# A change to a kernel

A Trainium2 kernel in raw Bass. Each change is traced through the code before it is run; then its result is given, and at the end why.

## The inputs

From the reference program:

~~~python
kernel_name = 'mk_adaln_d2_jaxref_r8_111f4b'
~~~

The reference program's inputs, by name, type and shape:

~~~text
L0_attn_x: float32 [8, 512, 128]
L0_attn_w_qkv: float32 [128, 384]
L0_attn_b_qkv: float32 [384]
L0_attn_w_proj: float32 [128, 128]
L0_attn_b_proj: float32 [128]
L0_ffn_W1: float32 [8, 256, 128]
L0_ffn_b1: float32 [8, 256]
L0_ffn_W2: float32 [8, 128, 256]
L0_ffn_b2: float32 [8, 128]
L0_ffn_Wg: float32 [8, 128]
L0_ffn_bg: float32 [8]
L0_c: float32 [8, 128]
L0_wmod: float32 [128, 768]
L1_attn_Wq: float32 [128, 768]
L1_attn_Wk: float32 [128, 768]
L1_attn_Wv: float32 [128, 1536]
L1_attn_Wg: float32 [128, 1536]
L1_attn_Wo: float32 [1536, 128]
L1_attn_conv_q: float32 [768, 4]
L1_attn_conv_k: float32 [768, 4]
L1_attn_conv_v: float32 [1536, 4]
L1_attn_Wgk: float32 [128, 12]
L1_attn_Wb: float32 [128, 12]
L1_attn_b_b: float32 [12]
L1_attn_A_log: float32 [12]
L1_attn_dt_bias: float32 [12]
L1_attn_g_norm_weight: float32 [128]
L1_ffn_router_w: float32 [128, 8]
L1_ffn_w1: float32 [128, 512]
L1_ffn_b1: float32 [512]
L1_ffn_w2: float32 [512, 128]
L1_ffn_b2: float32 [128]
L1_c: float32 [8, 128]
L1_wmod: float32 [128, 768]
~~~

## The kernel

This version passes the check below. Parts that the changes do not touch are left out, as marked.

~~~python
from contextlib import ExitStack
import concourse.bass as bass
from concourse import mybir
F32 = mybir.dt.float32
BF16 = mybir.dt.bfloat16
U32 = mybir.dt.uint32
ALU = mybir.AluOpType
ACT = mybir.ActivationFunctionType
AX = mybir.AxisListType
P = 128
MASKED = -1.0e30
ENTER, LEAVE = (0, 3), 4
EXP_LN = "natural_log_exp_and_others"
IN_ROW = {
# ... lines 15 to 23 left out
    "dt_ready": 12, "g_ps": 12, "gd_ready": 12, "qk2_ps": 12, "pt_ready": 12,
    "bm_ready": 6, "dt_scaled": 6, "pt_scaled": 12, "b_out": 512, "b_in": 64, "t_ready": 4, "t_out": 64, "t_in": 512, "x_zero": 1, "lv_ps": 64, "lv_16": 24,
    "lv_sb": 40, "ks_ps": 12, "r_ready": 12, "qs_ps": 12, "qse_ready": 12, "yd_ps": 12, "dl_ready": 12, "pd_ps": 12,
    "o_ready": 12, "su_ps": 6, "sd_ready": 3, "s_ready": 7, "gt_ps": 12, "gate_ready": 12, "osq_ready": 6,
    "ot_ready": 4, "of_ready": 4, "on_ready": 3, "og_ready": 3, "og_ps": 12, "ogt_ready": 12, "wo_ps": 4,
    "wo_done": 4, "rt_ps": 1, "rt_d": 1, "rt_e": 1, "rt_ready": 1, "f_ps": 4, "f_sb": 4, "f2_ps": 1,
}
def at(b, signal, k, ahead=0):
    return b * IN_ROW[signal.name] + ahead * IN_ROW[signal.name] + k
def wide(ap, shape):
    return ap.unsqueeze(len(ap.shape)).to_broadcast(shape)
def adaln_two_layers(nc, L0_attn_x, L0_attn_w_qkv, L0_attn_b_qkv, L0_attn_w_proj, L0_attn_b_proj, L0_ffn_W1, L0_ffn_b1,
# ... lines 36 to 40 left out
    NT = T // P
# ... lines 42 to 49 left out
    NG, GH = 3, 4
# ... lines 51 to 63 left out
    with ExitStack() as ctx:
# ... lines 65 to 68 left out
        banks = ctx.enter_context(nc.psum_tensor("bank", [P, 8 * 512], F32))
        PS = [banks[:, 512 * i:512 * (i + 1)] for i in range(8)]
# ... lines 71 to 161 left out
        def gate(c):
# ... lines 163 to 222 left out
        pool_pro, dve_pro, act_pro = [ctx.enter_context(nc.semaphore(n)) for n in ("pool_pro", "dve_pro", "act_pro")]
        x_in, w_in, wc_in, gates_in = sig("x_in"), sig("w_in"), sig("wc_in"), sig("gates_in")
        v_pads = sig("v_pads")
        b2_gated, bp_gated, x_biased, lg_go = sig("b2_gated"), sig("bp_gated"), sig("x_biased"), sig("lg_go")
        xin_free, x_done, out_sent = sig("xin_free"), sig("x_done"), sig("out_sent")
        ln_var, ln_rstd, ln_xn, ln_ps, h_ready = [sig(n) for n in ("ln_var", "ln_rstd", "ln_xn", "ln_ps", "h_ready")]
        dve_step, act_step = sig("dve_step"), sig("act_step")
        qk_ps, qk_f, qk_parts, rest_made, v_ps, v_ready = [sig(n) for n in (
            "qk_ps", "qk_f", "qk_parts", "rest_made", "v_ps", "v_ready")]
        stacks_in = [sig("stacks_in_low"), sig("stacks_in_high")]
        parts_out = [sig("parts_out_q"), sig("parts_out_k")]
        s_ps, s_max, m_parts, m_ps, m_sb, m_out = [sig(n) for n in (
            "s_ps", "s_max", "m_parts", "m_ps", "m_sb", "m_out")]
        m_in = [sig("m_in_0"), sig("m_in_1")]
        st_ps, p_ready, pv_ps, y_sb, yt_ps, y_norm, y2_ps, y2_sb, proj_ps = [sig(n) for n in (
            "st_ps", "p_ready", "pv_ps", "y_sb", "yt_ps", "y_norm", "y2_ps", "y2_sb", "proj_ps")]
        lg_ps, top_d, top_e, comb_ready, ct_ps, ct_sb, b2_ps, hid_ps, hid_sb, moe_ps, moe_acc = [sig(n) for n in (
            "lg_ps", "top_d", "top_e", "comb_ready", "ct_ps", "ct_sb", "b2_ps", "hid_ps", "hid_sb", "moe_ps", "moe_acc")]
        gb_ps, gb_z, gb_e, gk_ready = [sig(n) for n in ("gb_ps", "gb_z", "gb_e", "gk_ready")]
        z_ps, tap0, taps, taps_added, qkv_t, vt_ps, v_tok, vd_ps, vd_ready = [sig(n) for n in (
            "z_ps", "tap0", "taps", "taps_added", "qkv_t", "vt_ps", "v_tok", "vd_ps", "vd_ready")]
        gm_ready, small_ps, kt_ps, qt_ps, dec_ready, k_sq, q_sq = [sig(n) for n in (
            "gm_ready", "small_ps", "kt_ps", "qt_ps", "dec_ready", "k_sq", "q_sq")]
        k_ss, q_ss, k_norm, q_norm, beta_ready, v_scaled, kd_ready = [sig(n) for n in (
            "k_ss", "q_ss", "k_norm", "q_norm", "beta_ready", "v_scaled", "kd_ready")]
        lower_ps = sig("lower_ps")
        l_ps, dt_ready, g_ps, gd_ready, qk2_ps, pt_ready, bm_ready = [sig(n) for n in (
            "l_ps", "dt_ready", "g_ps", "gd_ready", "qk2_ps", "pt_ready", "bm_ready")]
        dt_scaled, pt_scaled = sig("dt_scaled"), sig("pt_scaled")
        b_out, b_in, t_ready, t_out, t_in = [sig(n) for n in ("b_out", "b_in", "t_ready", "t_out", "t_in")]
        x_zero, lv_ps, lv_16, lv_sb, lv_go = [sig(n) for n in ("x_zero", "lv_ps", "lv_16", "lv_sb", "lv_go")]
        ks_ps, r_ready, qs_ps, qse_ready, yd_ps, dl_ready, pd_ps, o_ready, su_ps, sd_ready, s_ready = [sig(n) for n in (
            "ks_ps", "r_ready", "qs_ps", "qse_ready", "yd_ps", "dl_ready", "pd_ps", "o_ready", "su_ps", "sd_ready", "s_ready")]
        gt_ps, gate_ready, osq_ready, ot_ready, of_ready, on_ready, og_ready, og_ps, ogt_ready, wo_ps, wo_done = [
            sig(n) for n in ("gt_ps", "gate_ready", "osq_ready", "ot_ready", "of_ready", "on_ready", "og_ready", "og_ps",
                             "ogt_ready", "wo_ps", "wo_done")]
        rt_ps, rt_d, rt_e, rt_ready, f_ps, f_sb, f2_ps = [sig(n) for n in (
            "rt_ps", "rt_d", "rt_e", "rt_ready", "f_ps", "f_sb", "f2_ps")]
        ln_bank = PS[0]
        qk_banks, v_bank = PS[0:2], PS[2]
        y2_bank, proj_bank = PS[4], PS[5]
        max_banks, y_bank, yt_bank = [PS[0], PS[7]], PS[5], PS[7]
        HALF = [(t, range(h, h + n)) for t, n in enumerate((8, 4, 2, 2)) for h in range(0, HG, n)]
        NU = len(HALF)
        UNITS = [(t, range(hs.start + HG * i, hs.stop + HG * i)) for i in range(2) for t, hs in HALF]
        def unit_banks(u):
            return [(1, 3), (3, 5)][u % 2] if u < NU else [(3, 5), (6, 8)][(u - NU) % 2]
        def unit_scores(u):
            t, hs = UNITS[u]
            a, z = unit_banks(u)
            per_bank = len(hs) // 2
            pair = banks[:, 512 * a:512 * z].rearrange("p (i w) -> p i w", i=2)
            return pair[:, :, 0:per_bank * (t + 1) * P].rearrange("p i (h w) -> p i h w", h=per_bank)
        def score_t_bank(h, i):
            return PS[(3, 4, 6)[i] if h >= HG and h % 2 == 0 else i]
        logit_bank, comb_bank, b2_bank = PS[1], PS[0], PS[1]
        rt_bank = PS[0]
        def hid_bank(n):
            return PS[2 + n % 4]
        def moe_bank(e):
            return PS[6 + e % 2]
        gb_bank = PS[1]
        LEAD_TILES = NQK + 3
        def z_slot(n):
            return n if n < LEAD_TILES else n + 1
        def z_bank(n):
            return PS[2 + z_slot(n) % 3]
        def vd_slot(c):
            return [None, LEAD_TILES, NCT + 1, NCT + 2][c]
        def vd_bank(c):
            return PS[2 + vd_slot(c) % 3] if c else PS[6]
        def vt_bank(i):
            return PS[6 + i % 2]
        dec_bank, few_banks = PS[5], [PS[0], PS[1], PS[5]]
        def k_banks(c):
            return [PS[6:8], few_banks, PS[2:4], PS[2:4]][c]
        def q_banks(c):
            return PS[0:2] if c else PS[6:8]
        def l_banks(c):
            return few_banks if c < 2 else PS[2:5]
# ... lines 303 to 315 stand in the diff
            return PS[6 + j % 2]
        f2_bank = PS[5]
        Z_LEAD = 3
        act_stops = [NQK, NQK + 4, NCT]
        tap_stops = [LEAD_TILES, LEAD_TILES + 1, NCT]
        add_stops = [LEAD_TILES, LEAD_TILES + 1, NCT]
        def lots(stops):
            return [range(a, z) for a, z in zip([0] + stops, stops)]
        pe_stages = [("conv", 0), ("keys", 0), ("direct", 1), ("queries", 0), ("gram", 0), ("tile", 15), ("tile", 16), ("attend", 0),
                     ("tokens", 12), ("tile", 17), ("tokens", 13), ("tile", 18), ("tokens", 14), ("tile", 19), ("keys", 1), ("direct", 2),
                     ("queries", 1), ("mask", 1), ("tokens", 15), ("gram", 1), ("tokens", 16), ("direct", 3), ("attend", 1),
                     ("tokens", 17), ("tokens", 18), ("tokens", 19)]
        pe_stages += [("levels", 0), ("keys", 2), ("queries", 2), ("key_part", 0), ("mask", 2), ("unknowns", 0), ("query_part", 0),
                      ("outputs", 0), ("gate_first", 0), ("gram", 2), ("attend", 2), ("gate", 0)]
        pe_stages += [("levels", 1), ("keys", 3), ("queries", 3), ("key_part", 1), ("mask", 3), ("unknowns", 1), ("query_part", 1),
                      ("outputs", 1), ("turn_out", 0), ("gram", 3), ("project", 0), ("attend", 3), ("gate_first", 1)]
        pe_stages += [("levels", 2), ("key_part", 2), ("query_part", 2), ("unknowns", 2),
                      ("outputs", 2), ("turn_out", 1)]
        pe_stages += [("levels", 3), ("enter_norm", 1), ("gate", 3), ("enter_qkv", 1),
                      ("key_part", 3), ("query_part", 3), ("unknowns", 3), ("outputs", 3),
                      ("turn_out", 2), ("project", 2), ("turn_out", 3), ("project", 3)]
        act_stages = [("conv", 0), ("keys", 0), ("mask", 0), ("key_scale", 0), ("queries", 0), ("conv", 1),
                      ("keys", 1), ("queries", 1), ("key_scale", 1), ("mask", 1), ("conv", 2), ("query_scale", 0), ("query_scale", 1)]
        act_stages += [("levels", 0), ("keys", 2), ("queries", 2), ("mask", 2),
# ... lines 340 to 346 stand in the diff
        dve_stages = [("conv", 0), ("keys", 0), ("key_scale", 0), ("gram", 0), ("queries", 0), ("conv", 1), ("attend", 0), ("conv", 2),
                      ("keys", 1), ("subst", 0), ("queries", 1), ("key_scale", 1), ("gram", 1), ("attend", 1)]
# ... lines 349 to 356 stand in the diff
        pool_stages += [("levels", 0), ("scale_v", 0), ("decay_state", 0), ("scale_queries", 0), ("scale_v", 1), ("scale_decays", 2),
                        ("scale_queries", 1), ("gate_keys", 2), ("mask", 3), ("scale_v", 2), ("rms", 0)]
        pool_stages += [("decay_state", 1), ("scale_decays", 3), ("rms", 1), ("gate_keys", 3), ("scale_v", 3)]
        pool_stages += [("decay_state", 2), ("rms", 2), ("enter_qkv", 1), ("enter_q", 1), ("enter_k", 1)]
        const_loads = [
            (wproj[:, :], L0_attn_w_proj),
            (wo[:, :, :], L1_attn_Wo.rearrange("(h v) n -> v h n", h=HD)), (wgate[:, :], L1_attn_Wg),
            (w1[:, :], L1_ffn_w1), (w2[:, :, :], L1_ffn_w2.rearrange("(j p) n -> p j n", p=P)),
            (wgb[:, 0:HD], L1_attn_Wgk), (wgb[:, HD:2 * HD], L1_attn_Wb),
            (router0[:, :], L0_ffn_Wg.rearrange("e d -> d e")), (router1[:, :], L1_ffn_router_w),
            (conv[:, 0:NP, :], L1_attn_conv_q.rearrange("(n p) k -> p n k", p=P)),
            (conv[:, NP:NQK, :], L1_attn_conv_k.rearrange("(n p) k -> p n k", p=P)),
            (conv[:, NQK:NCV, :], L1_attn_conv_v.rearrange("(n p) k -> p n k", p=P)),
            (dt_bias[:, :], L1_attn_dt_bias.partition_broadcast(P)),
            (neg_a[:, :], L1_attn_A_log.partition_broadcast(P)),
            (beta_bias[:, :], L1_attn_b_b.partition_broadcast(P)),
            (gnorm[:, :], L1_attn_g_norm_weight.rearrange("(v a) -> v a", a=1)),
            (b1e[:, :].rearrange("p (e j) -> p e j", j=HT), L0_ffn_b1.rearrange("e (j p) -> p e j", p=P)),
            (b2e[:, :], L0_ffn_b2), (b1f[:, :], L1_ffn_b1.rearrange("(j p) -> p j", p=P)),
            (bproj[:, :], L0_attn_b_proj.partition_broadcast(P)), (b2f[:, :], L1_ffn_b2.partition_broadcast(P)),
            (bgate[:, :], L0_ffn_bg.partition_broadcast(P)),
        ]
        c_t = small[:, 0:2 * NB].rearrange("p (l b) -> p l b", l=2)
        w1raw = arena[:, 0:NE * HT * P].rearrange("p (n m) -> p n m", m=P)
        w2raw = arena[:, NE * HT * P:2 * NE * HT * P].rearrange("p (n m) -> p n m", m=P)
        wmod = arena[:, 2 * NE * HT * P:2 * NE * HT * P + 12 * D].rearrange("p (l j d) -> p l j d", l=2, j=6)
        g_rows = y32[0:NB, 0, :]
        g_tmp = y32[0:NB, 1, :]
        o = 14 * HW - 4 * 10 * P
        tap_rows = arena[:, o:o + 4 * VD * DV]
        wv_raw = arena[:, o + 4 * VD * DV:o + 4 * VD * DV + 2 * HD * DV].rearrange("p (i n) -> p i n", i=2)
        zero_src = arena[:, 5632:7424].bitcast(BF16)
        one_src = arena[0:PARTS * 8, 8192:8704].bitcast(BF16)
        const_loads += [
            (tap_rows, L1_attn_conv_v[(HD - VD) * DV:HD * DV, :].rearrange("n k -> (n k)").partition_broadcast(P)),
            (wv_raw[:, 0, :], L1_attn_Wv),
            (w1raw.rearrange("p (e j) d -> p e j d", j=HT), L0_ffn_W1.rearrange("e (j p) d -> p e j d", p=P)),
            (w2raw.rearrange("p (e j) m -> p e j m", j=HT), L0_ffn_W2.rearrange("e o (j m) -> o e j m", m=P)),
        ]
        first_loads = [
            (c_t[:, 0, :], L0_c.rearrange("b d -> d b")), (c_t[:, 1, :], L1_c.rearrange("b d -> d b")),
            (wmod[:, 0], L0_wmod.rearrange("p (j d) -> p j d", j=6)), (wmod[:, 1], L1_wmod.rearrange("p (j d) -> p j d", j=6)),
            (wqkv[:, :], L0_attn_w_qkv), (bqk[:, :], L0_attn_b_qkv[0:2 * D].rearrange("(s m) -> m s", s=2)),
            (bv[:, :], L0_attn_b_qkv[2 * D:3 * D].partition_broadcast(P)),
        ]
        FIRST_LOADS, CONSTS = 16 * len(first_loads), 16 * len(const_loads)
        NW = NE * HT
        ctx.enter_context(nc.allow_non_contiguous_dma("small constants, and blocks that change partitions"))
        block = ctx.enter_context(nc.Block())
        @block.tensor
        def _(pe):
            mm, tr = nc.tensor.matmul, nc.tensor.transpose
            pe.wait_ge(first_in, FIRST_LOADS)
            pe.wait_ge(silu_c, 1)
            pe.wait_ge(masks_made, 1)
            for i, (l, j) in enumerate([(l, j) for l in range(2) for j in (0, 1, 3, 4)]):
                mm(PS[0][:, i * NB:(i + 1) * NB], wmod[:, l, j, :], c_t[:, l, :], start=True, stop=True)
            for l in range(2):
                last = mm(PS[1][0:NB, l * 2 * D:(l + 1) * 2 * D].rearrange("b (j d) -> b j d", j=2), c_t[:, l, :],
                          wmod[:, l, 2::3, :], start=True, stop=True)
            last.then_inc(prologue_ps, 1)
            def keep_warm(bank, n):
                for _ in range(n):
                    mm(PS[bank][:, :], ident_bf[:, :], mask_k[:, :, :].rearrange("p h w -> p (h w)"), start=True, stop=True)
            def transpose_norm(b, k):
                pe.wait_ge(ln_xn, at(b, ln_xn, k + 1))
                for t in range(NT):
                    last = tr(ln_bank[:, t * P:(t + 1) * P], xn[:, t, :], ident[:, :])
                last.then_inc(ln_ps, 1)
            def enter_norm(b, ahead):
                transpose_norm(b, ENTER[ahead])
            def enter_qkv(b, ahead):
                pe.wait_ge(h_ready, at(b, h_ready, ENTER[ahead] + 1))
                if ahead:
                    pe.wait_ge(gate_ready, at(b, gate_ready, NG * (NT - 1)))
                for i in range(2):
                    mm(qk_banks[i][:, :], wqkv[:, i * D:(i + 1) * D], h_0, start=True, stop=True).then_inc(qk_ps, 1)
                for t in range(NT):
                    last = mm(v_bank[:, t * D:(t + 1) * D], h_0[:, t * P:(t + 1) * P], wqkv[:, 2 * D:3 * D], start=True, stop=True)
                last.then_inc(v_ps, 1)
            def scores(b, ahead, u):
# ... lines 438 to 441 left out
                elif u == NU:
                    pe.wait_ge(stacks_in[1], at(b, stacks_in[1], 32, ahead))
                    pe.wait_ge(s_max, at(b, s_max, NU - 1, ahead))
                elif u != 1 and u != NU + 1:
# ... lines 446 to 448 left out
                for i in range(2):
                    ps = PS[unit_banks(u)[0] + i][:, 0:per_bank * e].rearrange("p (h w) -> p h w", h=per_bank)
# ... lines 451 to 462 left out
            for i in range(2 * NW):
# ... lines 464 to 467 left out
                last = tr(PS[2 + n % 6][:, i % 4 * P:(i % 4 + 1) * P], raw[:, i % NW, :], ident[:, :])
# ... lines 469 to 474 left out
            with pe.Fori(0, NB) as b:
                lowers = [0]
                def layer_norm(k):
                    bank, n = {1: (7, 22), 2: (5, 24), LEAVE: (7, 2)}[k]
                    keep_warm(bank, n)
                    transpose_norm(b, k)
                    keep_warm(bank, 4)
# ... lines 482 to 485 left out
                def scores_t(h):
                    if h % HG == 0:
                        pe.wait_ge(m_in[h // HG], at(b, m_in[h // HG], 16))
                    for i, lot in enumerate(([0], [1], [2, 3])):
# ... lines 490 to 492 left out
                        elif h == HG:
                            pe.wait_ge(s_max, at(b, s_max, 2 * NU))
                        elif h:
# ... lines 496 to 531 left out
                keep_warm(1, 4)
# ... lines 533 to 610 left out
                def to_tokens(n):
# ... lines 612 to 616 left out
                    elif i >= 2:
# ... lines 618 to 628 left out
                def slot_free(m):
                    if m == LEAD_TILES + 3:
                        pe.wait_ge(vd_ready, at(b, vd_ready, 2))
                    elif m >= 3:
# ... lines 633 to 646 left out
                def convolve(i):
                    for n in range(LEAD_TILES):
                        if n == Z_LEAD:
                            decays()
                        elif n == 2 * Z_LEAD:
                            mask(0)
                        tile(n)
                        if n in (7, 8, 9):
                            direct_tap(0, n - 7)
                        elif n == 10:
                            direct_tap(0, 3).then_inc(vd_ps, 1)
                def to_rows(c, first, done, banks):
                    for i, lot in enumerate((range(0, 4), range(4, NP))):
                        if first == 0 and c < 2:
                            pe.wait_ge(k_sq, at(b, k_sq, 2 * c + i + 1))
                        for j in lot:
                            last = tr(banks[i][:, j % 4 * P:(j % 4 + 1) * P], qk_t[:, first + j, c * P:(c + 1) * P], ident[:, :])
                        last.then_inc(done, 1)
                def keys(c):
                    if c == 0:
                        keep_warm(7, 6)
                        pe.wait_ge(qkv_t, at(b, qkv_t, NQK))
                        pe.wait_ge(vd_ready, at(b, vd_ready, 1))
                    elif c == 1:
                        pe.wait_ge(pt_ready, at(b, pt_ready, NG))
                    elif c > 2:
                        pe.wait_ge(gate_ready, at(b, gate_ready, NG * (c - 2)))
                    to_rows(c, NP, kt_ps, k_banks(c))
                def queries(c):
                    if c == 1:
                        pe.wait_ge(pt_ready, at(b, pt_ready, NG))
                    to_rows(c, 0, qt_ps, q_banks(c))
                def mask(c):
                    pe.wait_ge(gm_ready, at(b, gm_ready, c + 1))
                    for g in range(NG):
                        if c == 0 and g == 0:
                            pe.wait_ge(dec_ready, at(b, dec_ready, 1))
                        elif c == 1 and g == 0:
                            pe.wait_ge(q_sq, at(b, q_sq, 2 * (c + 1)))
                        elif g == 0:
                            pe.wait_ge(k_sq, at(b, k_sq, 2 * (c + 1)))
                        ps = l_banks(c)[g]
                        mm(ps[:, :], later[:, :], gm[:, GH * g:GH * (g + 1), :].rearrange("p h w -> p (h w)"), start=True, stop=False)
                        mm(ps[:, :], ident_bf[:, :], mask_k[:, :, :].rearrange("p h w -> p (h w)"), start=False, stop=True).then_inc(l_ps, 1)
                def key_row(g, j):
                    h = range(HD)[HS[g]][j]
                    return h, slice(DK * (h % 2), DK * (h % 2) + DK)
                def key_products(c, banks, with_first, done, ready):
                    sl = slice(c * P, (c + 1) * P)
                    for n, (g, j) in enumerate(BY_ROWS):
                        if n == FIRST[g]:
                            ready(g)
                        if n == LOWER_FROM:
                            pe.wait_ge(lower_ps, lower())
                        h, rows = key_row(g, j)
                        last = mm(banks[g][:, j * P:(j + 1) * P], qk_t[rows, NP + h // 2, sl], qk_t[rows, with_first + h // 2, sl],
                                  start=True, stop=True)
                        if n == UPPER_DONE:
                            last.then_inc(lower_ps, 1)
                        if n == LAST[g]:
                            last.then_inc(done, 1)
                def gram(c):
                    if c < 2:
                        pe.wait_ge(dt_ready, at(b, dt_ready, NG * (c + 1)))
                    else:
                        pe.wait_ge(o_ready, at(b, o_ready, NG * (c - 1)))
                    key_products(c, g_banks(c), NP, g_ps, lambda g: None)
                def attend(c):
                    def multiplied(g):
                        if c < 2:
                            pe.wait_ge(gd_ready, at(b, gd_ready, NG * c + g + 1))
                    key_products(c, qk2_banks(c), 0, qk2_ps, multiplied)
                def levels(c):
                    n16, nsb = L_16 * c, L_SB * c
                    pe.wait_ge(t_in, at(b, t_in, 16 * NBK * (c + 1)))
                    if c >= 2:
                        pe.wait_ge(gd_ready, at(b, gd_ready, NG * (c + 1)))
                    if c == 0:
                        pe.wait_ge(vd_ready, at(b, vd_ready, NT))
                    if c + 1 < NT:
                        pe.wait_ge(gd_ready, at(b, gd_ready, NG * (c + 2)))
                        pe.wait_ge(pt_ready, at(b, pt_ready, NG * (c + 2)))
                    else:
                        pe.wait_ge(o_ready, at(b, o_ready, NG * c))
# ... lines 731 to 739 stand in the diff
                            gate_group(2, (4, 6, 7).index(s))
                        for g in range(NL):
                            if s == 1:
                                pe.wait_ge(lv_16, at(b, lv_16, n16 + g + 1))
                            elif s == 3:
                                pe.wait_ge(lv_16, at(b, lv_16, n16 + 2 * NL + g + 1))
                            elif s == 4:
                                pe.wait_ge(lv_sb, at(b, lv_sb, nsb + g + 1))
                            elif s == 6:
                                pe.wait_ge(lv_sb, at(b, lv_sb, nsb + NL + g + 1))
                            elif s == 7:
                                pe.wait_ge(lv_sb, at(b, lv_sb, nsb + 3 * NL + g + 1))
                            if s != 2 and s != 5:
                                pe.sem_inc(lv_go, 1)
                            ps = level_bank(s, g)
                            for j in range(LH):
                                h = LH * g + j
                                o = j * DK
                                if s == 6:
                                    last = mm(ps[DK:P, o:o + DK], bms[c % 2][0:DK, h, DK:P], tw[0:DK, h, :], start=True, stop=True)
                                    continue
                                if s == 7:
                                    last = mm(ps[0:DK, o:o + DK], u64[DK:P, h, :], xw[DK:P, h, DK:P], start=True, stop=True)
                                    continue
                                for q in (0, DK) if s != 4 else (0,):
                                    r = slice(q, q + DK)
                                    up, low = slice(q, q + 32), slice(q + 32, q + DK)
                                    if s == 0:
                                        out_at, lhs, rhs = ps[r, o:o + DK], bms[c % 2][r, h, r], t16[r, h, :]
                                    elif s == 1:
                                        out_at, lhs, rhs = ps[r, o:o + DK], ub[r, h, :], x16[r, h, :]
                                    elif s == 2:
                                        out_at, lhs, rhs = ps[r, o:o + DK], x16[r, h, :], ub[r, h, :]
                                    elif s == 3:
                                        out_at, lhs, rhs = ps[low, o:o + 32], bms[c % 2][up, h, low], tw[up, h, 0:32]
                                    elif s == 4:
                                        out_at, lhs, rhs = ps[low, o:o + 32], xw[low, h, low], u32[low, h, :]
                                    else:
                                        out_at, lhs, rhs = ps[up, o + 32:o + DK], u32[low, h, :], xw[low, h, low]
                                    last = mm(out_at, lhs, rhs, start=True, stop=True)
                            last.then_inc(lv_ps, 1)
                def gate_first(c):
# ... lines 782 to 787 stand in the diff
                        pe.wait_ge(gd_ready, at(b, gd_ready, NG * (c + 3)))
                        gate_group(c, 2)
                    else:
                        pe.wait_ge(lv_sb, at(b, lv_sb, L_SB * NT))
                        gate_group(c, 0)
                        gate_group(c, 1)
                        pe.wait_ge(wo_done, at(b, wo_done, 2))
                        gate_group(c, 2)
                def gate_group(c, g):
                    mm(gate_banks(c)[g][:, :], h_t[:, c * P:(c + 1) * P], wgate[:, g * 512:(g + 1) * 512], start=True, stop=True).then_inc(gt_ps, 1)
                def state_products(c, first, done, banks):
                    sl = slice(c * P, (c + 1) * P)
                    for n, (g, j) in enumerate(BY_ROWS):
                        if n == LOWER_FROM:
                            pe.wait_ge(lower_ps, lower())
                        h, rows = key_row(g, j)
                        last = mm(banks[g][:, j * P:(j + 1) * P], qk_t[rows, first + h // 2, sl], state[rows, h // 2, :], start=True, stop=True)
                        if n == UPPER_DONE:
                            last.then_inc(lower_ps, 1)
                        if n == LAST[g]:
                            last.then_inc(done, 1)
                def key_part(c):
                    pe.wait_ge(s_ready, at(b, s_ready, 2 * c + 1))
                    if c + 1 == NT:
                        pe.wait_ge(h_ready, at(b, h_ready, ENTER[1] + 1))
                    pe.wait_ge(lv_sb, at(b, lv_sb, L_SB * (c + 1)))
                    if c == 0:
# ... lines 815 to 822 stand in the diff
                        pe.wait_ge(q_sq, at(b, q_sq, 2 * (c + 3)))
                        pe.wait_ge(dt_ready, at(b, dt_ready, NG * (c + 3)))
                    elif c + 1 == NT:
                        pe.wait_ge(qk_f, at(b, qk_f, 2, 1))
                        pe.wait_ge(v_ready, at(b, v_ready, 1, 1))
                    state_products(c, 0, qs_ps, low_banks)
                def unknowns(c):
                    for g in range(NG):
                        if g == 0 and c == 0:
                            pe.wait_ge(x_zero, at(b, x_zero, 1))
# ... lines 833 to 838 stand in the diff
                        last.then_inc(yd_ps, 1)
                def outputs(c):
                    if c + 1 < NT:
                        pe.wait_ge(kd_ready, at(b, kd_ready, c + 1))
                        for i, lot in enumerate((range(0, 4), range(4, NP))):
                            pe.wait_ge(dl_ready, at(b, dl_ready, NG * c + (2 if i == 0 else 3)))
                            ps = su_banks[i]
                            for n in lot:
                                for s in range(2):
                                    last = mm(ps[DK * s:DK * (s + 1), n % 4 * DV:(n % 4 + 1) * DV], kd[:, c % 2, 2 * n + s, :],
                                              dl[:, 2 * n + s, :], start=True, stop=True)
                            last.then_inc(su_ps, 1)
                    if c < 2:
                        pe.wait_ge(pt_scaled, at(b, pt_scaled, 6 * (c + 1)))
                    for g in range(NG):
                        if c + 1 == NT:
                            pe.wait_ge(dl_ready, at(b, dl_ready, NG * c + g + 1))
                        pe.wait_ge(qse_ready, at(b, qse_ready, NG * c + g + 1))
                        ps = low_banks[g]
                        for j, h in enumerate(range(HD)[HS[g]]):
                            last = mm(ps[:, j * P:(j + 1) * P], pt[:, c % 2, h, :], dl[:, h, :], start=True, stop=True)
                        last.then_inc(pd_ps, 1)
                def turn_out(c):
                    if c + 1 < NT:
                        pe.wait_ge(og_ready, at(b, og_ready, c + 1))
                    for g in range(NG):
                        if c + 1 == NT:
                            pe.wait_ge(on_ready, at(b, on_ready, g + 1))
                        if g == 0 and c + 2 < NT:
                            pe.wait_ge(s_ready, at(b, s_ready, 2 * c + 5))
                        ps = og_banks[g]
                        for j in range(GH):
                            last = tr(ps[:, j * P:(j + 1) * P], og[:, GH * g + j, :], ident[:, :])
                        last.then_inc(og_ps, 1)
                def project(c, lot=range(HD)):
                    ps = wo_bank(c)
                    if lot.start == 0:
                        pe.wait_ge(ogt_ready, at(b, ogt_ready, NG * (c + 1)))
                    for h in lot:
                        last = mm(ps[:, 0:D], ogt[:, h, :], wo[:, h, :], start=(h == 0), stop=(h == HD - 1))
                    if lot.stop == HD:
                        last.then_inc(wo_ps, 1)
                walk = {"conv": convolve, "tile": tile, "direct": direct, "tokens": to_tokens, "keys": keys, "queries": queries, "mask": mask, "gram": gram, "attend": attend,
                        "levels": levels, "project": project,
                        "gate_first": gate_first, "gate": gate_proj, "turn_out": turn_out, "key_part": key_part, "query_part": query_part,
                        "unknowns": unknowns, "outputs": outputs,
                        "enter_norm": lambda ahead: enter_norm(b, ahead), "enter_qkv": lambda ahead: enter_qkv(b, ahead)}
                for name, c in pe_stages:
                    if name in walk:
                        walk[name](c)
                keep_warm(7, 8)
                pe.wait_ge(wo_done, at(b, wo_done, NT - 1))
                scores(b, 1, 0)
                scores(b, 1, 1)
                layer_norm(LEAVE)
                ps = rt_bank
                for t in range(NT):
                    last = mm(ps[:, t * NE:(t + 1) * NE], h_t[:, t * P:(t + 1) * P], router1[:, :], start=True, stop=True)
                last.then_inc(rt_ps, 1)
                for j in range(FT):
                    if j >= 2:
                        pe.wait_ge(f_sb, at(b, f_sb, j - 1))
                    mm(f_bank(j)[:, :], w1[:, j * P:(j + 1) * P], h_t[:, :], start=True, stop=True).then_inc(f_ps, 1)
                    scores(b, 1, 2 + j)
                scores(b, 1, 2 + FT)
                pe.wait_ge(f_sb, at(b, f_sb, FT))
                ps = f2_bank
                for t in range(NT):
                    for j in range(FT):
                        last = mm(ps[:, t * D:(t + 1) * D], hid1[:, j, t * P:(t + 1) * P], w2[:, j, :], start=(j == 0), stop=(j == FT - 1))
                    if t + 1 == NT:
                        last.then_inc(f2_ps, 1)
                    scores(b, 1, 3 + FT + t)
                keep_warm(7, 8)
                move_maxima(b, 1, 0)
                keep_warm(7, 4)
        @block.vector
        def _(dve):
            V = nc.vector
            pro = [0]
# ... lines 919 to 931 left out
            ps4 = PS[0][:, 0:8 * NB].rearrange("p (n k b) -> p n k b", k=2, b=NB)
# ... lines 933 to 935 left out
            then(V.tensor_copy(g_tmp, PS[1][0:NB, :]))
# ... lines 937 to 941 left out
            def turn_weights():
                for n in range(2 * NW // 4):
                    dve.wait_ge(prologue_ps, n + 2)
                    dst = w1t if n < NW // 4 else w2t
                    V.tensor_copy(dst[:, n % (NW // 4) * 4:n % (NW // 4) * 4 + 4, :],
                                  PS[2 + n % 6][:, :].rearrange("p (n m) -> p n m", m=P)).then_inc(weights_turned, 1)
# ... lines 948 to 1014 left out
            with dve.Fori(0, NB) as b:
# ... lines 1016 to 1139 left out
                def gram(c):
                    for g, hs in enumerate(HS):
# ... lines 1142 to 1144 left out
                        elif g != 1:
# ... lines 1146 to 1149 left out
                        V.tensor_tensor(bms[c % 2][:, hs, :], g_banks(c)[g][:, :].rearrange("p (h t) -> p h t", h=GH), dt[:, hs, :], ALU.mult).then_inc(gd_ready, 1)
                def attend(c):
# ... lines 1152 to 1154 left out
                def subst(c):
# ... lines 1156 to 1169 left out
                def levels(c):
                    dve.wait_ge(t_in, at(b, t_in, 16 * NBK * (c + 1)))
                    for s in range(3):
                        for g in range(NL):
# ... lines 1174 to 1180 left out
                            elif s == 1:
# ... lines 1182 to 1190 left out
                def differences(c):
# ... lines 1192 to 1198 left out
                def outputs(c):
# ... lines 1200 to 1214 left out
                def rms(c):
# ... lines 1216 to 1233 left out
                def scale(c):
# ... lines 1235 to 1237 left out
                    for g in range(NG):
                        dve.wait_ge(gate_ready, at(b, gate_ready, NG * c + g + 1))
                        if g == 0 and c + 1 == NT:
                            dve.wait_ge(og_ps, at(b, og_ps, NG * c))
                        for h in range(GH * g, GH * (g + 1)):
                            last = V.scalar_tensor_tensor(og[:, h, :], ob[:, h, :], fac[:, 1, h:h + 1], gate(c)[:, h, :], ALU.mult, ALU.mult)
# ... lines 1244 to 1247 left out
                def project(c):
# ... lines 1249 to 1251 left out
                    V.tensor_tensor(xs[:, c, :], xs[:, c, :], wide_x(c), ALU.add).then_inc(wo_done, 1)
                def wide_x(c):
                    return xn[:, c, :]
                walk = {"conv": convolve, "keys": keys, "queries": queries, "key_scale": key_scale, "gram": gram, "attend": attend, "subst": subst, "levels": levels, "differences": differences, "outputs": outputs, "rms": rms, "scale": scale,
                        "project": project}
# ... lines 1257 to 1259 left out
                for name, c in dve_stages:
                    if name in walk and (name, c) != ("rms", NT - 1):
                        walk[name](c)
                dve.wait_ge(wo_done, at(b, wo_done, NT))
# ... lines 1264 to 1308 left out
        def _(act):
# ... lines 1310 to 1325 left out
            def deviation(b, k):
                act.wait_ge(ln_var, at(b, ln_var, k + 1))
                A.activation(lnv[:, :], mv[:, 1, :], ACT.Ln, scale=1.0 / D, bias=eps5[:, 0:1]).then_inc(act_step, 1)
                act.wait_ge(act_step, step())
                A.activation(rstd[:, :], lnv[:, :], ACT.Exp, scale=-0.5).then_inc(ln_rstd, 1)
# ... lines 1331 to 1351 left out
            with act.Fori(0, NB) as b:
# ... lines 1353 to 1359 left out
                for h in range(HA):
# ... lines 1361 to 1363 left out
                    for i, n in enumerate((T, T - P, T - 2 * P + P)):
                        act.wait_ge(st_ps, at(b, st_ps, 3 * h + i + 1))
                        A.activation(p_t[h // 4 % 2][:, h % 4, c0:c0 + n], score_t_bank(h, i)[:, 0:n], ACT.Exp, scale=SA).then_inc(p_ready, 1)
# ... lines 1367 to 1388 left out
                A.activation(zb, zb, ACT.Exp, scale=-1.0)
# ... lines 1390 to 1392 left out
                def first_tap(n):
# ... lines 1394 to 1396 left out
                    A.activation(acc[:, n % 4, :], z_bank(n)[:, :], ACT.Identity, scale=conv[:, n, 3:4])
                    A.activation(second(n)[:, 0:T - 1], z_bank(n)[:, 0:T - 1], ACT.Identity, scale=conv[:, n, 2:3]).then_inc(tap0, 1)
# ... lines 1399 to 1423 left out
                def convolve(i):
# ... lines 1425 to 1429 left out
                    for n in lots(act_stops)[i]:
# ... lines 1431 to 1435 left out
                        elif n == NQK + 1:
                            direct(1)
                        elif n == NQK + 5:
                            direct(2)
                        elif n == NQK + 7:
# ... lines 1441 to 1445 left out
                        elif n == NQK + 7:
# ... lines 1447 to 1464 left out
                def key_scale(c):
# ... lines 1466 to 1468 left out
                    A.activation(rn[:, c, HD:2 * HD], ssq[:, c, HD:2 * HD], ACT.Exp, scale=0.5).then_inc(act_step, 1)
                    act.wait_ge(act_step, step())
                    A.activation(ssq[:, c, HD:2 * HD], ssq[:, c, HD:2 * HD], ACT.Exp, scale=-1.0).then_inc(k_norm, 1)
                def query_scale(c):
# ... lines 1473 to 1475 left out
                    A.activation(rn[:, c, 0:HD], ssq[:, c, 0:HD], ACT.Exp, scale=-0.5).then_inc(q_norm, 1)
# ... lines 1477 to 1482 left out
                def levels(c):
                    lower = [(slice(32, 64), slice(0, 32)), (slice(96, P), slice(64, 96))]
                    for s in range(3, 8):
                        if s == 6 and c + 1 == NT:
                            enter_stats(b, 1)
                        for g in range(NL):
# ... lines 1489 to 1494 left out
                            elif s == 4:
                                r, q = lower[0]
                                ins = A.mul(tw[r, hs, q], ps[r, :, q], -1.0)
                            elif s == 5:
                                for r, q in lower:
                                    ins = A.mul(xw[q, hs, r], ps[q, :, 32:DK], -1.0)
                            elif s == 6:
# ... lines 1502 to 1505 left out
                def gate_silu(c):
                    if c + 1 < NT:
                        nc.scalar.preload_act_table_set("silu_and_others")
                    for g in range(NG):
# ... lines 1510 to 1512 left out
                        A.activation(gate(c)[:, GH * g:GH * (g + 1), :].rearrange("p h v -> p (h v)"), gate_banks(c)[g][:, :], ACT.Silu).then_inc(gate_ready, 1)
                    if c != 2:
                        nc.scalar.preload_act_table_set(EXP_LN)
                def query_part(c):
# ... lines 1517 to 1522 left out
                def unknowns(c):
# ... lines 1524 to 1530 left out
                def rms(c):
                    act.wait_ge(ot_ready, at(b, ot_ready, c + 1))
                    A.activation(fac[:, 0, :], fac[:, 0, :], ACT.Ln, scale=1.0 / DV, bias=eps5[:, 0:1]).then_inc(act_step, 1)
                    act.wait_ge(act_step, step())
                    A.activation(fac[:, 2, :], fac[:, 0, :], ACT.Exp, scale=-0.5).then_inc(of_ready, 1)
                def project(c):
# ... lines 1537 to 1540 left out
                walk = {"conv": convolve, "keys": keys, "queries": queries, "key_scale": key_scale, "query_scale": query_scale,
                        "mask": mask, "levels": levels, "gate": gate_silu, "query_part": query_part, "unknowns": unknowns, "square": square, "rms": rms, "project": project,
                        "enter_stats": lambda ahead: enter_stats(b, ahead), "enter_qkv": lambda ahead: enter_qkv(b, ahead)}
                for name, c in act_stages:
# ... lines 1545 to 1557 left out
        def _(pool):
# ... lines 1559 to 1628 left out
            with pool.Fori(0, NB) as b:
# ... lines 1630 to 1651 left out
                def gram(c):
                    for g, hs in enumerate(HS):
                        pool.wait_ge(gd_ready, at(b, gd_ready, NG * c + g + 1))
# ... lines 1655 to 1670 left out
                def levels(c):
# ... lines 1672 to 1685 left out
                def rms(c):
# ... lines 1687 to 1689 left out
                walk = {"conv": convolve, "mask": mask, "gram": gram, "gate_keys": gate_keys, "levels": levels, "scale_v": scale_v, "decay_state": decay_state, "scale_decays": scale_decays, "scale_queries": scale_queries, "rms": rms,
                        "enter_qkv": lambda ahead: enter_qkv(b, ahead), "enter_q": lambda ahead: enter_q(b, ahead),
                        "enter_k": lambda ahead: enter_k(b, ahead)}
                for name, c in pool_stages:
                    if name in walk and (name, c) != ("rms", NT - 1):
                        walk[name](c)
        @block.sync
        def _(sp):
# ... lines 1698 to 1736 left out
            with sp.Fori(0, NB) as b:
# ... lines 1738 to 1750 left out
                for c in range(NT):
                    if c < 2:
                        sp.wait_ge(bm_ready, at(b, bm_ready, NG * (c + 1)))
                    else:
                        sp.wait_ge(gd_ready, at(b, gd_ready, NG * (c + 1)))
# ... lines 1756 to 1794 left out
~~~

## The check

Each version is built for the chip and then run in the instruction-level simulator with its race detector on. The run must end, and the outputs must be finite and agree with the reference within bounds. A version can fail by a data race, a semaphore race, a deadlock, NaN or inf, wrong values, a read of memory that it has not written, or a refusal by the build. The simulator fills memory that was never written with NaN and refuses most reads of bytes that still belong to an earlier tile.

## Change 1, to the kernel above

~~~diff
--- before.py
+++ after.py
@@ -303,13 +303,13 @@
         def g_banks(c):
             return few_banks if c < 2 else PS[0:3]
         def qk2_banks(c):
-            return few_banks if c < 2 else PS[3:6]
+            return few_banks if c < 2 else PS[3:6] if c == 2 else [PS[4], PS[5], PS[6]]
         low_banks, high_banks, ks_banks, su_banks = PS[0:3], PS[3:6], PS[5:8], PS[6:8]
         og_banks = PS[5:8]
         def wo_bank(c):
-            return [PS[6], PS[6], PS[1], PS[0]][c]
+            return [PS[3], PS[6], PS[1], PS[0]][c]
         def gate_banks(c):
-            return [[PS[7], PS[6], PS[2]], [PS[7], PS[2], PS[3]], [PS[2], PS[7], PS[3]], [PS[4], PS[5], PS[6]]][c]
+            return [[PS[7], PS[6], PS[2]], [PS[7], PS[2], PS[6]], [PS[2], PS[7], PS[3]], [PS[4], PS[5], PS[6]]][c]
         def level_bank(s, g):
             return PS[s % 2 * 4 + g]
         def f_bank(j):
@@ -340,7 +340,7 @@
                        ("unknowns", 0), ("key_scale", 2), ("query_scale", 2), ("query_part", 0)]
         act_stages += [("gate", 0), ("levels", 1), ("rms", 0), ("keys", 3), ("queries", 3), ("mask", 3),
                        ("unknowns", 1), ("key_scale", 3), ("query_scale", 3), ("query_part", 1), ("project", 0)]
-        act_stages += [("levels", 2), ("rms", 1), ("gate", 1), ("query_part", 2), ("unknowns", 2), ("project", 1)]
+        act_stages += [("rms", 1), ("gate", 1), ("levels", 2), ("query_part", 2), ("unknowns", 2), ("project", 1)]
         act_stages += [("levels", 3), ("rms", 2), ("gate", 2), ("gate", 3),
                        ("enter_q", 1), ("enter_k", 1), ("enter_qkv", 1), ("query_part", 3), ("unknowns", 3),
                        ("square", 3), ("project", 2), ("rms", 3), ("scale", 3), ("project", 3)]
@@ -349,8 +349,8 @@
         dve_stages += [("levels", 0), ("subst", 1), ("keys", 2), ("differences", 0), ("queries", 2), ("key_scale", 2),
                        ("outputs", 0), ("gram", 2), ("attend", 2)]
         dve_stages += [("levels", 1), ("rms", 0), ("subst", 2), ("differences", 1), ("keys", 3), ("queries", 3), ("scale", 0), ("key_scale", 3),
-                       ("outputs", 1), ("gram", 3), ("attend", 3)]
-        dve_stages += [("levels", 2), ("project", 0), ("rms", 1), ("subst", 3), ("differences", 2), ("scale", 1), ("outputs", 2)]
+                       ("outputs", 1), ("gram", 3), ("rms", 1), ("attend", 3)]
+        dve_stages += [("levels", 2), ("project", 0), ("subst", 3), ("differences", 2), ("scale", 1), ("outputs", 2)]
         dve_stages += [("levels", 3), ("enter_stats", 1), ("project", 1), ("rms", 2), ("enter_norm", 1), ("enter_h", 1), ("scale", 2), ("enter_qkv", 1),
                        ("differences", 3), ("outputs", 3), ("square", 3), ("scale", 3), ("project", 2), ("project", 3)]
         pool_stages = [("mask", 0), ("conv", 0), ("gram", 0), ("conv", 1), ("gate_keys", 0), ("mask", 1), ("conv", 2), ("gram", 1), ("gate_keys", 1), ("mask", 2)]
@@ -731,9 +731,12 @@
                     for s in range(8):
                         if c < 2:
                             keep_warm(3, {3: 4, 4: 2, 6: 2}.get(s, 0))
-                        elif c == 2 and s in (3, 4):
-                            keep_warm(3, {3: 1, 4: 0}[s])
-                            gate_group(1, s - 2)
+                        elif c == 2:
+                            if s == 1:
+                                gate_group(1, 2)
+                            elif s == 3:
+                                pe.wait_ge(gate_ready, at(b, gate_ready, NG + 1))
+                            keep_warm(7, {3: 4, 4: 3, 6: 3, 7: 2}.get(s, 0))
                         elif c == 3 and s in (1, 3):
                             project(1, range(0, 4) if s == 1 else range(4, HD))
                         elif c == 3 and s in (4, 6, 7):
@@ -782,6 +785,8 @@
                     if c == 0:
                         pe.wait_ge(s_ready, at(b, s_ready, 3))
                     gate_group(c, 0)
+                    if c == 1:
+                        gate_group(c, 1)
                 def gate_proj(c):
                     if c == 0:
                         gate_group(c, 1)
@@ -815,8 +820,6 @@
                         pe.wait_ge(v_tok, at(b, v_tok, NTOK))
                     else:
                         pe.wait_ge(gate_ready, at(b, gate_ready, NG * (c if c + 1 < NT else NT)))
-                    if c == 2:
-                        pe.wait_ge(wo_done, at(b, wo_done, 1))
                     state_products(c, NP, ks_ps, ks_banks)
                 def query_part(c):
                     if c + 2 < NT:
@@ -833,6 +836,8 @@
                         if g < 2 and c + 2 < NT:
                             pe.wait_ge(dt_ready, at(b, dt_ready, NG * (c + 2) + g + 2))
                         pe.wait_ge(r_ready, at(b, r_ready, NG * c + g + 1))
+                        if c == 2 and g == 0:
+                            pe.wait_ge(wo_done, at(b, wo_done, 1))
                         ps = high_banks[g]
                         for j, h in enumerate(range(HD)[HS[g]]):
                             last = mm(ps[:, j * P:(j + 1) * P], xw[:, h, :], rb[:, h, :], start=True, stop=True)
~~~

### Trace

1. The diff, hunk by hunk.
   - Bank maps: `qk2_banks(3)` goes from banks 3, 4, 5 to 4, 5, 6. `wo_bank(0)` goes from 6 to 3. `gate_banks(1)[2]` goes from 3 to 6; its first two stay 7 and 2.
   - ScalarE order: `("rms", 1), ("gate", 1)` move ahead of `("levels", 2)`.
   - VectorE order: `("rms", 1)` moves ahead of `("attend", 3)`.
   - TensorE `levels(2)`: `gate_group(1, 2)` at s=1, a wait on `gate_ready` at s=3, and warm-up matmuls into bank 7. Groups 1 and 2 at s=3 and s=4 go away.
   - `gate_first(1)` now issues groups 0 and 1.
   - `key_part(2)` loses its wait on `wo_done`.
   - `unknowns(2)` gains that wait before its first write, after the `r_ready` wait.

2. Bank 3 as `wo_bank(0)`. The TensorE order is `("unknowns", 1), ("query_part", 1), ("outputs", 1), ("turn_out", 0), ("gram", 3), ("project", 0), ("attend", 3), ("gate_first", 1)`. `unknowns(1)` writes `high_banks`, which are 3, 4, 5. Could `project(0)` overwrite bank 3 before its result is used? `outputs(1)` waits for `dl_ready` at `NG * c + 3` = 6, so all three groups of chunk 1 have been turned into `dl`. Bank 3 is free, and bank 4 is too.

3. Banks 4, 5, 6 for `attend(3)`. `turn_out(0)` writes `og_banks` 5, 6, 7 after `s_ready` 5, the same value that `key_part(2)` awaits, so the state update that reads banks 6 and 7 is through. `project(0)` then waits for `ogt_ready` at 3, after which 5, 6, 7 have been copied out. It precedes `attend(3)` in TensorE order. Bank 6 no longer carries the projection, so this write is covered.

4. `wo_done`. It guarded bank 6 in `key_part(2)`, since `ks_banks` are 5, 6, 7. Bank 6 now holds gate group 2, and `key_part(2)` still waits for `gate_ready` at NG*2 = 6, after all three Silu reads of `gate(1)`. Bank 3 is next written by `unknowns(2)`, g=0, and the moved wait for `wo_done` 1 stands ahead of that matmul. VectorE's `project(0)` comes after its `levels(2)`, which does not need TensorE's `unknowns(2)`. No cycle shows here.

5. Gate counts. `gate(0)` brings `gt_ps` to 3. `gate_first(1)` makes 5 and `levels(2)` at s=1 makes 6, in group order 0, 1, 2. ScalarE `gate(1)` thus finds its inputs without needing its own `levels(2)`. At s=3 TensorE waits for `gate_ready` at NG + 1 = 4, the Silu read of bank 7, before `keep_warm(7, 4)`. ScalarE can deliver that before entering `levels(2)`: `rms(1)` there waits for `ot_ready` 2, from VectorE's `rms(1)`, now ahead of `attend(3)`. The body of that VectorE stage is left out, and no printed line makes it need `attend(3)`. The printed order gives no deadlock.

6. Gate group 2 into bank 6 at s=1 of `levels(2)`. `attend(3)` also used bank 6. `levels(2)` starts by waiting for `pt_ready` at NG*4 = 12 and `gd_ready` at 12, so VectorE has finished both `gram(3)` and `attend(3)`. The level banks are `PS[s % 2 * 4 + g]`. `lv_ps` has 64 per row, 16 per chunk over eight stages, so NL = 2 and the banks are 0, 1, 4, 5. Bank 6 is clear of them.

7. Gate groups in `gate_first(1)`. Group 0 goes to bank 7, last held by `turn_out(0)` and released by the `ogt_ready` wait in `project(0)`. Group 1 goes to `gate_banks(1)[1]` = bank 2, now issued before `levels(2)`. Who else holds bank 2 at that point? `g_banks(3)` is `PS[0:3]`, so `gram(3)` leaves its third product group in bank 2. VectorE reads it: `V.tensor_tensor(bms[c % 2][:, hs, :], g_banks(c)[g][:, :]...).then_inc(gd_ready, 1)`. The third read of chunk 3 is the increment to `gd_ready` 12.

8. Does any wait put that read before the new write? Following TensorE from `gram(3)` onward:
   - `gram(3)` itself waits for `o_ready` 6, before its own products exist.
   - `project(0)` waits for `ogt_ready` 3, which concerns chunk 0's turned output from before `gram(3)`.
   - `attend(3)` calls `multiplied(g)`, whose wait on `gd_ready` stands under `if c < 2:`, so it is skipped. Its other wait is on `lower_ps`, which the printed TensorE code raises itself.
   - `gate_first(1)` has one wait, under `if c == 0:`, so it is skipped as well.

   The first wait for `gd_ready` 12 is in `levels(2)`, after `gate_first(1)`. In the earlier version group 1 was issued at s=3 of that stage, behind it.

9. Could the copy to `ogt` imply the read indirectly? The line that raises `ogt_ready` is left out. Its input is complete at `og_ps` 3, ahead of `gram(3)`, and nothing printed makes it follow VectorE's `gram(3)`. VectorE's `scale(0)`, which writes `og`, comes earlier than `gram(3)`. No edge from the bank 2 read to TensorE appears.

10. What follows. TensorE can issue `gate_group(1, 1)`, a 512-column write over the whole of bank 2, while VectorE has yet to read or is reading the Gram products there. Issue order on TensorE says nothing about VectorE. The Trainium skill's PSUM page states that a TensorE write and a VectorE access in one bank and quadrant at once is a collision error, and that accesses need a semaphore guard by bank. If the write came first, `bms` for chunk 3 would take gate projections, but the missing ordering is met before any value comparison.

11. Weighing. The moves of banks 3 and 6 and the shifted `wo_done` wait are covered. The early write of gate group 1 to bank 2 lacks an order against VectorE's `gram(3)` read on every printed path. A race detector would be expected to report it, a data race on PSUM bank 2. Wrong values rank behind that. What remains open is only an ordering in lines left out.

Verdict before the run: it fails with a data race (chance of passing: 7 in 100).

### Result

The version failed with a data race.

~~~text
PsumBankConflict: PSUM bank conflict (core 0): PE WRITE(bank) and the earlier DVE READ(bank) both use PSUM bank 2, partitions 0-31, and nothing orders them: the earlier instruction is DVE instruction #420 and engine PE is only synchronized with DVE instructions through #417.
Prior Instruction I-4044 : DVE TensorTensor wait:S[dt_scaled]>=R[DVE_tmp_4041] out=[dt.float32@bm2_set+1024:[[1536, 128], [1, 512]]] in=[dt.float32@bank_set+1024:[[4096, 128], [1, 512]], dt.float32@arena_set+7168:[[21504, 128], [1, 512]]] op=AluOpType.mult  update:S[gd_ready]++1
Current Instruction I-1926 :  PE Matmult out=[dt.float32@bank_set+1024:[[4096, 128], [1, 512]]] in=[dt.float32@wgate_set+512:[[1536, 128], [1, 512]], dt.float32@h_pad_set+136:[[520, 128], [1, 128]]] start_tensor_calc=True stop_tensor_calc=True tile_size=(128, 128) tile_position=(0, 0)  update:S[gt_ps]++1
~~~

## Trying a fix

Steps 7 and 8 found it: PE I-1926 writes gate group 1 into bank 2 while DVE #420 (I-4044) may still be reading it; PE knows DVE only through #417. Group 1 needs `gd_ready` 12 first; waiting between groups leaves group 0 early.

~~~diff
--- before.py
+++ after.py
@@ -787,4 +787,5 @@
                     gate_group(c, 0)
                     if c == 1:
+                        pe.wait_ge(gd_ready, at(b, gd_ready, NG * (c + 3)))
                         gate_group(c, 1)
                 def gate_proj(c):
~~~

For c = 1 the wait asks for `gd_ready` 12, the increment of I-4044, so the bank 2 read precedes the write. VectorE's `gram(3)` uses products issued before `gate_first(1)`, and `levels(2)` asks for the same count next, so a new deadlock is unlikely. The remaining risk is a hidden SBUF reuse: `gate(1)` and `rms(1)` run earlier, and their storage and some stage bodies are left out. A pass is likely. Chance of passing: 80 in 100.

The patched version passed the check.

The run confirms that the missing order on bank 2 was the only fault the check met; it raised nothing on deadlock or on the SBUF reuse that the forecast feared in left-out bodies. The patched version was not run on a chip. The wait is a cure: completion of the third read raises the awaited count. It gives up issuing group 1 ahead of that read; group 0 and the rest of the change stay.

## Why change 1 failed

The deciding rule is the Trainium skill's PSUM page: two engines in one bank and quadrant at once raise a collision, and a colliding read mostly returns wrong data. A chip is therefore exposed whenever the accesses overlap, and also without an overlap where the write lands before the read (not run). Before the change, group 1 was issued at s=3 of `levels(2)`, behind that stage's own wait on `gd_ready`, so the order came with the stage.

The trace in hindsight. The forecast was right, and by the real cause. Step 8 decided it, and the message names exactly the pair that it found unordered. Recounted values hold: NL = 2, level banks 0, 1, 4, 5, `o_ready` 6, `s_ready` 5, `gate_ready` 4 and 6.

Steps 5 and 6 leaned on left-out bodies, VectorE's `rms` and `attend`, and step 9 on the left-out line that raises `ogt_ready`. The message settles step 9: no edge arrived that way. The patched version keeps the moved `wo_done` wait and the bank changes, and the check raised nothing against those.

To carry over. When a matmul is issued earlier in a stage list, find the reads and writes of its PSUM bank by other engines that must come before it, and check that a semaphore wait still orders each of them ahead of it. Here the wait remained in the stage that the matmul had left.
